# A change to a kernel

A Trainium2 kernel in raw Bass. Each change is traced through the code before it is run; then its result is given, and at the end why.

## The inputs

From the reference program:

~~~python
kernel_name = 'mk_decoder_preln_d1_seqx_r4_06ee3f'
~~~

The reference program's inputs, by name, type and shape:

~~~text
x: float32 [2, 1024, 256]
ctx_1024: float32 [2, 77, 256]
mask_BxS2_ik0: int32 [2, 77]
L0_attn_W_in: float32 [256, 4096]
L0_attn_b_in: float32 [4096]
L0_attn_W_out: float32 [1024, 256]
L0_attn_b_out: float32 [256]
L0_xattn_Wq: float32 [256, 256]
L0_xattn_bq: float32 [256]
L0_xattn_Wk: float32 [256, 256]
L0_xattn_bk: float32 [256]
L0_xattn_Wv: float32 [256, 256]
L0_xattn_bv: float32 [256]
L0_xattn_Wo: float32 [256, 256]
L0_xattn_bo: float32 [256]
L0_ffn_gate_w: float32 [8, 256]
L0_ffn_rms_w: float32 [256]
L0_ffn_W1: float32 [8, 704, 256]
L0_ffn_W2: float32 [8, 704, 256]
L0_ffn_W3: float32 [8, 256, 704]
~~~

## The kernel

This version passes the check below. Parts that the changes do not touch are left out, as marked.

~~~python
from contextlib import ExitStack
import concourse.bass as bass
from concourse import mybir
ALU = mybir.AluOpType
ACT = mybir.ActivationFunctionType
AX = mybir.AxisListType
F32 = mybir.dt.float32
F32R = mybir.dt.float32r
U32 = mybir.dt.uint32
P = 128
B, T, D = 2, 1024, 256
H, DH = 16, 64
DC = D // P
NT = B * T // P
SB = T // P
HALF = T // 2
G = B * H
PAIRS = G // 2
EPS_D, EPS_LN, EPS_RMS = 1e-4, 1e-5, 1e-6
XH, XD = 16, D // 16
KC = 77
HPB = 4
HPC = XH // DC
LOGITS = ((0, 0, 0, 6), (1, 0, 6, 2), (1, 2, 8, 4), (2, 0, 12, 4))
LBANKS = ((0, 0, 6), (1, 6, 6), (2, 12, 4))
E, DE = 8, 704
NC = -(-DE // P)
DEH = DE // 2
ET = 2 * NT + E
NEG = -1e9
C_ID, C_SEL, C_SCALE, C_ONE, C_LO, C_HM, C_IOTA, C_W = 0, 128, 192, 193, 194, 195, 203, 211
R_TRI, R_ONES, R_POS, R_TILE, R_STEP, R_EXCL, R_SIGN, R_TOK = 0, P, 2 * P, 3 * P, 3 * P + ET, 3 * P + ET + NT, 3 * P + ET + NT + 9 * E, 3 * P + ET + NT + 10 * E
R_W = R_TOK + NT
# ... lines 34 to 57 left out
def program(nc, x, ctx_t, mask, w_in, b_in, w_out, w_x, b_cols, rows_in, gate_w, w1, w2, w3, consts, r_consts, out):
    with ExitStack() as ctx:
        def sb(name, shape, dt=F32):
            return ctx.enter_context(nc.sbuf_tensor(name, shape, dt))
        def psum(name, shape, dt=F32):
            return ctx.enter_context(nc.psum_tensor(name, shape, dt))
        def sem(name):
            return ctx.enter_context(nc.semaphore(name))
        ps_s = psum("ps_s", [P, 2, T])
        ps_o = psum("ps_o", [P, T])
        ps_p = psum("ps_p", [P, T])
        h_t = nc.dram_tensor("h_t", [PAIRS, P, T], F32, kind="Internal").ap()
        y_rows = nc.dram_tensor("y_rows", [NT * P, D], F32, kind="Internal").ap()
        o_rows = nc.dram_tensor("o_rows", [ET * P, D], F32, kind="Internal").ap()
        cst = sb("cst", [P, C_W])
        x_sb = sb("x_sb", [P, NT, D])
        xn_t = sb("xn_t", [P, DC, B * T])
# ... lines 75 to 78 left out
        w_head = sb("w_head", [P, 2, DC, 4 * DH])
        b_qk = sb("b_qk", [P, H])
        b_vg = sb("b_vg", [P, H])
        qk = sb("qk", [P, T])
# ... lines 83 to 89 left out
        vg = sb("vg", [P, 2, T])
        v_aug = sb("v_aug", [P, 2, SB, P])
        wts = sb("wts", [P, 2, SB, T])
        rinv = sb("rinv", [P, T])
        g_r = sb("g_r", [P, T])
        h_pair = sb("h_pair", [P, T])
        eps_d = sb("eps_d", [P, 1])
        eps_ln = sb("eps_ln", [P, 1])
        w_o = sb("w_o", [P, H // 2, D])
        w_x_sb = sb("w_x_sb", [P, 4, DC, D])
        ctx_sb = sb("ctx_sb", [P, DC, B * KC])
        b_qk_x = sb("b_qk_x", [P, 2 * DC])
# ... lines 102 to 134 left out
        room = wts[:].rearrange("p a b t -> p (a b t)")
        room_at = [0]
        def take(n):
            room_at[0] += n
            return room[:, room_at[0] - n:room_at[0]]
# ... lines 140 to 142 left out
        w_end = room_at[0]
# ... lines 144 to 146 left out
        h_sb = take(2 * DE).rearrange("p (s n) -> p s n", s=2)
        h_tt = take(2 * NC * P).rearrange("p (s n t) -> p s n t", s=2, n=NC)
        o_sb = take(2 * D).rearrange("p (s d) -> p s d", s=2)
        room_at[0] = w_end
        oh_lo = take(2 * NT * P).rearrange("p (r s) -> p r s", s=P)
        oh_hi = take(2 * NT * ET).rearrange("p (r e) -> p r e", e=ET)
        rc = take(R_W)
# ... lines 154 to 171 left out
        names = ("x_in", "c_in", "stats_ok", "aggr_ok", "std_ok", "rstd_ok", "xn_ok", "tr_ok", "xnt_ok",
                 "w_even", "w_odd", "qk_proj", "vg_proj", "norm_mm", "v_turned", "s_ready", "av_done",
                 "qk_ok", "hi_ok", "vg_ok", "norms_ok", "norms_hi_ok", "split_ok", "v_ok", "max_ok", "h_ok",
                 "sq_ok", "gr_ok", "sqrt_ok", "ln_ok", "w_ok", "rln_ok", "r_ok", "h_out", "eps_ok",
                 "kv_mm", "k_ok", "kv_ok", "mask_ok", "xb_ok",
                 "ht_in", "y_mm", "pt_mm", "xt_mm", "avx_mm", "q_mm", "ot_mm", "lg_mm", "out_mm", "yt_mm", "gl_mm",
                 "x1_ok", "st_ok", "mv_ok", "xn2_ok", "xnt2_ok", "ptd_ok", "den_ok", "o_ok", "qt_ok", "ot_ok", "l_ok",
# ... lines 179 to 185 left out
        S_ = type("Sems", (), s)
# ... lines 187 to 189 left out
        def rs_rows(par):
            return slice(64, 128) if par == 0 else slice(0, 64)
        def v_rows(par):
            return slice(0, 64) if par == 0 else slice(64, 128)
        @block.sync
        def _(sp):
            sp.dma_start(x_sb[:], x.rearrange("b (n p) d -> p (b n) d", p=P)).then_inc(S_.x_in, 16)
            sp.dma_start(cst[:], consts).then_inc(S_.c_in, 16)
            sp.dma_start(b_qk[:], b_in[0]).then_inc(S_.c_in, 16)
            sp.dma_start(b_vg[:], b_in[1]).then_inc(S_.c_in, 16)
            for c in range(DC):
                sp.dma_start(ctx_sb[:, c], ctx_t[c * P:(c + 1) * P]).then_inc(S_.c_in, 16)
            for k in range(4):
                sp.dma_start(w_x_sb[:, k], w_x[k].rearrange("(c p) n -> p c n", p=P)).then_inc(S_.c_in, 16)
            sp.dma_start(b_qk_x[:], b_cols).then_inc(S_.c_in, 16)
            for k in range(4):
                sp.dma_start(brow[:, k], rows_in[k:k + 1].partition_broadcast(P)).then_inc(S_.c_in, 16)
            sp.dma_start(mask_i[:], mask.partition_broadcast(P)).then_inc(S_.c_in, 16)
            sp.dma_start(gate_sb[:], gate_w.rearrange("(c p) e -> p c e", p=P)).then_inc(S_.c_in, 16)
            sp.dma_start(w_o[:], w_out.rearrange("(q p) n -> p q n", p=P)).then_inc(S_.c_in, 16)
            def load_head(col, par):
                src = w_in.rearrange("(c p) n -> p c n", p=P)[:, :, bass.ds(col, 4 * DH)]
                sp.dma_start(w_head[:, par], src).then_inc((S_.w_even, S_.w_odd)[par], 16)
            def store_pair(p):
                sp.wait_ge(S_.x_in, 16)
                sp.wait_ge(S_.h_ok, 2 * p + 2)
                sp.dma_start(h_t[bass.ds(p, 1)].rearrange("a p t -> p (a t)"), h_pair[:]).then_inc(S_.h_out, 16)
            load_head(0, 0)
            load_head(4 * DH, 1)
            for b in range(B):
                p0 = b * H // 2
                with sp.Fori(max(p0, 1), p0 + H // 2) as p:
                    for par in range(2):
                        sp.wait_ge(S_.vg_proj, 2 * p + par - 1)
                        load_head(((p - p0) * 2 + par) * 4 * DH, par)
                    store_pair(p - 1)
            store_pair(PAIRS - 1)
            sp.wait_ge(S_.h_out, 16 * PAIRS)
            def load_tile(i):
                src = h_t.rearrange("(b q) p t -> b p q t", b=B)[bass.ds((i >> 3) & 1, 1), :, :, bass.ds((i & 7) * P, P)]
                sp.dma_start(h_tile, src.rearrange("b p q t -> p (b q) t")).then_inc(S_.ht_in, 16)
            def store_rows(i):
                sp.wait_ge(S_.x_in, 16)
                sp.wait_ge(S_.y_ok, i + 1)
                sp.dma_start(y_rows[bass.ds(i * P, P)], y_n).then_inc(S_.yr_out, 16)
            def load_expert(e, slot):
                for k, w in enumerate((w1, w2)):
                    sp.dma_start(w12[:, slot, k], w[bass.ds(e, 1)].rearrange("e (c p) n -> p (e c) n", p=P)).then_inc(S_.e_in, 16)
                sp.dma_start(w3_sb[:, slot, 0:NC - 1], w3[bass.ds(e, 1), 0:(NC - 1) * P].rearrange(
                    "e (n p) d -> p (e n) d", p=P)).then_inc(S_.e_in, 16)
                sp.dma_start(w3_sb[0:DE - (NC - 1) * P, slot, NC - 1], w3[bass.ds(e, 1), (NC - 1) * P:DE].rearrange(
                    "e p d -> p (e d)")).then_inc(S_.e_in, 16)
            load_tile(0)
            sp.wait_ge(S_.av_done, G)
            sp.dma_start(rc, r_consts).then_inc(S_.rc_in, 16)
            load_expert(0, 0)
            sp.wait_ge(S_.e_in, 64)
# ... lines 247 to 269 left out
            sp.wait_ge(S_.done, 64)
        @block.tensor
        def _(pe):
            pe.wait_ge(S_.c_in, 272)
            for b in range(B):
                for c in range(DC):
                    for cc in range(DC):
# ... lines 277 to 292 left out
                    mm.then_inc(S_.tr_ok, 1)
            pe.wait_ge(S_.xnt_ok, NT // 4 * DC)
            pe.wait_ge(S_.kv_ok, 1)
            def project(g, p, par, first):
                tok = ((p >> 3) & 1) * T
                pe.wait_ge((S_.w_even, S_.w_odd)[par], 16 * (p + 1))
                if not first:
                    pe.wait_ge(S_.v_ok, g)
                for th in range(2):
                    for c in range(DC):
                        mm = pe.matmul(ps_p[:, th * HALF:(th + 1) * HALF], w_head[:, par, c, 0:P],
                                       xn_t[:, c, bass.ds(tok + th * HALF, HALF)], start=c == 0, stop=c == DC - 1)
                mm.then_inc(S_.qk_proj, 1)
                pe.wait_ge(S_.qk_ok, g + 1)
                for th in range(2):
                    for c in range(DC):
                        mm = pe.matmul(ps_p[:, th * HALF:(th + 1) * HALF], w_head[:, par, c, P:2 * P],
                                       xn_t[:, c, bass.ds(tok + th * HALF, HALF)], start=c == 0, stop=c == DC - 1)
                mm.then_inc(S_.vg_proj, 1)
                pe.wait_ge(S_.vg_ok, g + 1)
                pe.wait_ge(S_.sq_ok, g + 1)
                for th in range(2):
                    mm = pe.matmul(ps_p[64:128, th * HALF:(th + 1) * HALF], cst[:, C_SEL:C_SEL + 64],
                                   qk_sq[:, th * HALF:(th + 1) * HALF], start=True, stop=True)
                mm.then_inc(S_.norm_mm, 1)
                pe.wait_ge(S_.c_in, 272)
                pe.wait_ge(S_.norms_ok, g + 1)
                for b in range(SB):
                    mm = pe.transpose(ps_p[:, b * DH:(b + 1) * DH], vg[0:64, par, b * P:(b + 1) * P],
                                      cst[0:64, C_ID:C_ID + 64])
                mm.then_inc(S_.v_turned, 1)
            def distances(g, b, first):
                if b == 0:
                    pe.wait_ge(S_.split_ok, g + 1)
                if not first or b >= 2:
                    pe.wait_ge(S_.max_ok, 8 * g + b - 1)
                for th in range(2):
                    t = slice(th * HALF, (th + 1) * HALF)
                    pe.matmul(ps_s[:, b % 2, t], ka[:, b * P:(b + 1) * P], qa[:, t], start=True, stop=False)
                    mm = pe.matmul(ps_s[:, b % 2, t], kb[:, b * P:(b + 1) * P], qb[:, t], start=False, stop=True)
                mm.then_inc(S_.s_ready, 1)
            def values(g, par, b, first):
                if b == 0:
                    pe.wait_ge(S_.v_ok, g + 1)
                    if not first:
                        pe.wait_ge(S_.h_ok, g)
                if b % 2 == 0:
                    pe.wait_ge(S_.w_ok, 4 * g + b // 2 + 1)
                for th in range(2):
                    t = slice(th * HALF, (th + 1) * HALF)
                    mm = pe.matmul(ps_o[:, t], v_aug[:, par, b, :], wts[:, par, b, t], start=b == 0, stop=b == SB - 1)
                if b == SB - 1:
                    mm.then_inc(S_.av_done, 1)
            def head(g, p, par, n):
                project(g, p, par, n == 0)
                for b in range(SB):
                    distances(g, b, n == 0)
                    if n >= 1:
                        values(g - 1, 1 - par, b, n == 1)
            head(0, 0, 0, 0)
            head(1, 0, 1, 1)
            with pe.Fori(1, PAIRS) as p:
                head(2 * p, p, 0, 2)
                head(2 * p + 1, p, 1, 2)
            for b in range(SB):
                values(G - 1, 1, b, False)
            bank_a, bank_b, bank_x = ps_o[:, 0:512], ps_o[:, 512:1024], ps_s[:, 1, 512:1024]
            def attn_out(i, part, n):
                if part == 0:
                    if n == 0:
                        pe.wait_ge(S_.h_ok, G)
                    else:
                        pe.wait_ge(S_.x1_ok, i)
                    pe.wait_ge(S_.ht_in, 16 * (i + 1))
                for q in range(part * H // 4, (part + 1) * H // 4):
                    mm = pe.matmul(bank_a[:, 0:D], h_tile[:, q, :], w_o[:, q, :], start=q == 0, stop=q == H // 2 - 1)
                if part:
                    mm.then_inc(S_.y_mm, 1)
# ... lines 371 to 379 left out
            def query(i):
                pe.wait_ge(S_.xnt2_ok, i + 1)
                for c in range(DC):
                    for cc in range(DC):
                        mm = pe.matmul(bank_b[:, c * P:(c + 1) * P], w_x_sb[:, 0, cc, c * P:(c + 1) * P], xn2_t[:, cc, :],
                                       start=cc == 0, stop=cc == DC - 1)
                mm.then_inc(S_.q_mm, 1)
# ... lines 387 to 415 left out
            def turn_o(i):
                pe.wait_ge(S_.o_ok, i + 1)
                for c in range(DC):
                    mm = pe.transpose(bank_x[:, c * P:(c + 1) * P], o_x.rearrange("p h d -> p (h d)")[:, c * P:(c + 1) * P], ident)
                mm.then_inc(S_.ot_mm, 1)
            def x_out(i):
                pe.wait_ge(S_.ot_ok, i + 1)
                for c in range(DC):
                    mm = pe.matmul(bank_x[:, 0:D], o_t[:, c, :], w_x_sb[:, 3, c, :], start=c == 0, stop=c == DC - 1)
                mm.then_inc(S_.out_mm, 1)
            def turn_y(i, queries):
                pe.wait_ge(S_.y_ok, i + 1)
                if queries:
                    pe.wait_ge(S_.qt_ok, i + 3)
                for c in range(DC):
                    mm = pe.transpose(bank_b[:, c * P:(c + 1) * P], y_n[:, c * P:(c + 1) * P], ident)
                mm.then_inc(S_.yt_mm, 1)
            def gates(i):
                pe.wait_ge(S_.yt_ok, i + 1)
                for c in range(DC):
                    mm = pe.matmul(bank_b[:, 0:E], y_tile[:, c, :], gate_sb[:, c, :], start=c == 0, stop=c == DC - 1)
                mm.then_inc(S_.gl_mm, 1)
            def step(t, n, s1=True, s2=True, s3=True, s4=True):
                if s3:
                    turn_p(t - 2, 0, n - 2)
                    turn_p(t - 2, 1, n - 2)
                if s2:
                    turn_x(t - 1, n - 1)
                if s3:
                    turn_p(t - 2, 2, n - 2)
                    turn_p(t - 2, 3, n - 2)
                if s2:
                    query(t - 1)
                    logits(t - 1, n - 1)
                if s3:
                    x_values(t - 2, n - 2)
                if s1:
                    attn_out(t, 0, n)
                if s4:
                    turn_y(t - 3, s2)
                if s3:
                    turn_o(t - 2)
                if s1:
                    attn_out(t, 1, n)
                if s4:
                    gates(t - 3)
                if s3:
                    x_out(t - 2)
# ... lines 464 to 496 left out
                                       w12[:, bass.ds(slot, 1), k, c, j * DEH:(j + 1) * DEH], start=c == 0, stop=c == DC - 1)
                mm.then_inc(S_.ug_mm, 1)
            def turn_h(i, par, lead):
                pe.wait_ge(S_.c_in, 272)
                pe.wait_ge(S_.hm_ok, 2 * i + 2)
                for n in range(NC):
                    m = min(P, DE - n * P)
                    if n == 0 and not lead:
                        pe.wait_ge(S_.hta_ok, i)
                    if n == 4 and not lead:
                        pe.wait_ge(S_.htd_ok, i)
                    mm = pe.transpose(ps_p[0:m, n * P:(n + 1) * P], h_sb[:, par, n * P:n * P + m], ident)
                    if n == 3:
                        mm.then_inc(S_.th_a, 1)
                mm.then_inc(S_.th_b, 1)
# ... lines 512 to 521 left out
            def slot_of(i):
                return pe.value_load(tab_i[0:1, bass.ds(ET + i, 1)], min_val=0, max_val=1)
# ... lines 524 to 549 left out
        def _(dve):
# ... lines 551 to 572 left out
                dve.wait_ge(S_.tr_ok, k + 1)
                dve.tensor_copy(xn_t[:, c, n * 512:(n + 1) * 512],
                                ps_s[:, (k % 4) // 2, (k % 2) * 512:(k % 2) * 512 + 512]).then_inc(S_.xnt_ok, 1)
            dve.wait_ge(S_.c_in, 272)
            dve.tensor_scalar(mask_f[:].rearrange("p b k -> p (b k)"), mask_i[:], NEG, None, ALU.mult)
            dve.wait_ge(S_.kv_mm, 1)
            for b in range(B):
# ... lines 580 to 588 left out
                vv = dve.tensor_tensor(v_x[:, b, :, 0:XD], ps_p[0:KC, HALF + b * D:HALF + (b + 1) * D].rearrange("p (h d) -> p h d", d=XD),
                                       brow[0:KC, 1].rearrange("p (h d) -> p h d", d=XD), ALU.add)
            vv.then_inc(S_.kv_ok, 1)
            def prepare(g, p, par, n):
                first = n == 0
                hd = (p & (H // 2 - 1)) * 2 + par
                dve.wait_ge(S_.qk_proj, g + 1)
                if not first:
                    dve.wait_ge(S_.sq_ok, g)
                    dve.wait_ge(S_.s_ready, 8 * g)
                dve.tensor_scalar(qk[:], ps_p[:], b_qk[:, bass.ds(hd, 1)], cst[:, C_SCALE:C_SCALE + 1],
                                  ALU.add, ALU.mult).then_inc(S_.qk_ok, 1)
                dve.wait_ge(S_.qk_ok, g + 1)
                dve.tensor_copy(qa[0:64], qk[0:64])
                dve.tensor_copy(ka[64:128], qk[64:128]).then_inc(S_.hi_ok, 1)
                dve.tensor_copy(qb[0:64], qk[0:64])
                dve.tensor_copy(ka[0:64], qk[64:128])
                dve.wait_ge(S_.hi_ok, g + 1)
                dve.tensor_tensor(qa[64:128], qk[0:64], qa[0:64], ALU.subtract)
                dve.tensor_tensor(kb[0:64], qk[64:128], ka[64:128], ALU.subtract)
                dve.wait_ge(S_.vg_proj, g + 1)
                if n >= 2:
                    dve.wait_ge(S_.gr_ok, g - 1)
                dve.tensor_scalar(vg[:, par], ps_p[:], b_vg[:, bass.ds(hd, 1)], None, ALU.add).then_inc(S_.vg_ok, 1)
                dve.wait_ge(S_.norm_mm, g + 1)
                dve.tensor_scalar(norms[64:128], ps_p[64:128], cst[64:128, C_ONE:C_ONE + 1], None,
                                  ALU.add).then_inc(S_.norms_ok, 1)
                dve.wait_ge(S_.norms_ok, g + 1)
                dve.tensor_copy(norms_hi[64:128], norms[64:128]).then_inc(S_.norms_hi_ok, 1)
                dve.wait_ge(S_.norms_hi_ok, g + 1)
                dve.scalar_tensor_tensor(out=qb[64:96], in0=norms_hi[64:96].bitcast(F32), scalar=cst[64:96, C_LO:C_LO + 1],
                                         in1=norms[64:96], op0=ALU.mult, op1=ALU.add)
                dve.scalar_tensor_tensor(out=kb[64:96], in0=norms_hi[96:128].bitcast(F32), scalar=cst[96:128, C_LO:C_LO + 1],
                                         in1=norms[96:128], op0=ALU.mult, op1=ALU.add).then_inc(S_.split_ok, 1)
                dve.wait_ge(S_.v_turned, g + 1)
                dve.tensor_copy(v_aug[:, par, :, v_rows(par)],
                                ps_p[:, 0:SB * DH].rearrange("p (b d) -> p b d", d=DH)).then_inc(S_.v_ok, 1)
            def guard(g, par, b):
                dve.wait_ge(S_.s_ready, 8 * g + b + 1)
                dve.tensor_scalar(wts[:, par, b, :], ps_s[:, b % 2, :], 0.0, None, ALU.max).then_inc(S_.max_ok, 1)
            def gate(g, p, par, first):
                dve.wait_ge(S_.gr_ok, g + 1)
                if par == 0 and not first:
                    dve.wait_ge(S_.h_out, 16 * p)
                dve.tensor_tensor(h_pair[v_rows(par)], ps_o[v_rows(par)], g_r[64:128], ALU.mult).then_inc(S_.h_ok, 1)
            def head(g, p, par, n):
                prepare(g, p, par, n)
                if n >= 2:
                    gate(g - 2, p - 1, par, False if not isinstance(p, int) else p == 1)
                for b in range(SB):
                    guard(g, par, b)
            head(0, 0, 0, 0)
            head(1, 0, 1, 1)
            head(2, 1, 0, 2)
            head(3, 1, 1, 2)
            with dve.Fori(2, PAIRS) as p:
                head(2 * p, p, 0, 2)
                head(2 * p + 1, p, 1, 2)
            gate(G - 2, PAIRS - 1, 0, False)
            gate(G - 1, PAIRS - 1, 1, False)
            bank_a, bank_b, bank_x = ps_o[:, 0:512], ps_o[:, 512:1024], ps_s[:, 1, 512:1024]
            def xt(i):
                return x_sb[:, bass.ds(i, 1), :].rearrange("p a d -> p (a d)")
            def residual(i, n):
# ... lines 653 to 655 left out
                else:
                    dve.wait_ge(S_.x1b_ok, i)
                dve.tensor_tensor(x1s[:], xt(i), bank_a[:, 0:D], ALU.add).then_inc(S_.x1_ok, 1)
                dve.wait_ge(S_.x1_ok, i + 1)
                dve.bn_stats(st2[:, 0, :], x1s[:]).then_inc(S_.st_ok, 1)
# ... lines 661 to 665 left out
            def norm_x(i, n):
                dve.wait_ge(S_.r1_ok, i + 1)
                dve.wait_ge(S_.mv_ok, i + 1)
                if n >= 1:
                    dve.wait_ge(S_.xt_mm, i)
                dve.tensor_scalar(xn2, x1s[:], mv2[:, 0, 0:1], r2[:, 0:1], ALU.subtract, ALU.mult).then_inc(S_.xn2_ok, 1)
            def copy_xt(i):
                dve.wait_ge(S_.xt_mm, i + 1)
                dve.tensor_copy(xn2_t.rearrange("p c t -> p (c t)"), bank_b[:, 0:D]).then_inc(S_.xnt2_ok, 1)
            def copy_q(i):
                dve.wait_ge(S_.q_mm, i + 1)
                for c in range(DC):
                    q = dve.tensor_scalar(q_t[:, c], bank_b[:, c * P:(c + 1) * P], b_qk_x[:, c:c + 1], XD ** -0.5, ALU.add, ALU.mult)
                q.then_inc(S_.qt_ok, 1)
# ... lines 680 to 694 left out
            def probs_t(i, k, n):
                dve.wait_ge(S_.pt_mm, 4 * i + k + 1)
                if n >= 1:
                    dve.wait_ge(S_.avx_mm, i)
                dve.tensor_copy(p_t[:, HPB * k:HPB * (k + 1), :].rearrange("p h t -> p (h t)"),
                                ps_p[0:KC, HALF:2 * HALF]).then_inc(S_.ptd_ok, 1)
            def divide(i):
                dve.wait_ge(S_.avx_mm, i + 1)
                av = bank_x[:, 0:XH * (XD + 1)].rearrange("p (h d) -> p h d", d=XD + 1)
                dve.reciprocal(den[:], av[:, :, XD]).then_inc(S_.den_ok, 1)
                dve.wait_ge(S_.den_ok, i + 1)
                dve.tensor_tensor(o_x, av[:, :, 0:XD], den[:].unsqueeze(2).broadcast_to([P, XH, XD]), ALU.mult).then_inc(S_.o_ok, 1)
            def copy_o(i):
                dve.wait_ge(S_.ot_mm, i + 1)
                dve.tensor_copy(o_t.rearrange("p c t -> p (c t)"), bank_x[:, 0:D]).then_inc(S_.ot_ok, 1)
# ... lines 710 to 717 left out
            def moments2(i):
                dve.wait_ge(S_.xb_ok, 1)
                dve.wait_ge(S_.st2_ok, i + 1)
                dve.bn_aggr(mv2[:, 1, :], st2[:, 1, :]).then_inc(S_.mv2_ok, 1)
            def norm_x2(i, n):
                dve.wait_ge(S_.r2_ok, i + 1)
                if n >= 1:
                    dve.wait_ge(S_.base_ok, i)
                dve.tensor_scalar(xin, x2s[:], mv2[:, 1, 0:1], r2[:, 1:2], ALU.subtract, ALU.mult).then_inc(S_.xin_ok, 1)
            def expert_in(i, n):
                dve.wait_ge(S_.r3_ok, i + 1)
                if n >= 1:
                    dve.wait_ge(S_.yr_out, 16 * i)
                dve.scalar_tensor_tensor(out=y_n, in0=xin, scalar=r2[:, 2:3], in1=brow[:, 3], op0=ALU.mult,
                                         op1=ALU.mult).then_inc(S_.y_ok, 1)
            def copy_y(i):
                dve.wait_ge(S_.yt_mm, i + 1)
                dve.tensor_copy(y_tile.rearrange("p c t -> p (c t)"), bank_b[:, 0:D]).then_inc(S_.yt_ok, 1)
            def copy_gates(i):
                dve.wait_ge(S_.gl_mm, i + 1)
                dve.tensor_copy(gl[:, bass.ds(i, 1), :].rearrange("p a e -> p (a e)"), bank_b[:, 0:E]).then_inc(S_.gl_ok, 1)
            def step(t, n, s1=True, s2=True, s3=True, s4=True):
                if s3:
                    probs_t(t - 2, 1, n - 2)
                if s2:
                    copy_xt(t - 1)
                if s4:
                    norm_x2(t - 3, n - 3)
                if s3:
                    probs_t(t - 2, 3, n - 2)
                if s2:
                    copy_q(t - 1)
                if s4:
                    expert_in(t - 3, n - 3)
                if s2:
                    mask_max(t - 1, n - 1)
                if s3:
                    divide(t - 2)
                if s4:
                    copy_y(t - 3)
                if s3:
                    copy_o(t - 2)
                if s1:
                    residual(t, n)
                if s4:
                    copy_gates(t - 3)
                if s3:
                    residual2(t - 2, n - 2)
                if s1:
                    norm_x(t, n)
                if s3:
                    moments2(t - 2)
# ... lines 770 to 851 left out
            def copy_in(i, par, n):
                dve.wait_ge(S_.yt2_mm, i + 1)
                if n >= 2:
                    dve.wait_ge(S_.ug_mm, 2 * i - 2)
                dve.tensor_copy(y_tt[:, par].rearrange("p c t -> p (c t)"), ps_o[:, 0:D]).then_inc(S_.ytt_ok, 1)
            def gated(i, par, j, n):
                dve.wait_ge(S_.silu_ok, 2 * i + j + 1)
                if j == 0 and n >= 2:
                    dve.wait_ge(S_.th_b, i - 1)
                t = slice(j * DEH, (j + 1) * DEH)
                dve.tensor_tensor(h_sb[:, par, t], s_up[:, t], ps_s[:, 1, j * HALF:j * HALF + DEH], ALU.mult).then_inc(S_.hm_ok, 1)
# ... lines 863 to 869 left out
            def expert_tile(i, par, n, last=False):
                gated(i, par, 0, n)
                if n >= 1:
                    copy_h(i - 1, 1 - par, n - 1)
                gated(i, par, 1, n)
                if not last:
                    copy_in(i + 1, 1 - par, n + 1)
# ... lines 877 to 889 left out
            for c in range(4):
                dve.wait_ge((S_.og0, S_.og1, S_.og2, S_.og3)[c], 16 * 2 * NT // 4)
                for k in range(2):
                    for i in range(c * NT // 4, (c + 1) * NT // 4):
                        q = dve.scalar_tensor_tensor(out=x_sb[:, i], in0=o_tok[:, k, i], scalar=pw[:, 3 + k, i:i + 1],
                                                     in1=x_sb[:, i], op0=ALU.mult, op1=ALU.add)
                    q.then_inc(S_.sum_ok if k == 0 else S_.acc_ok, 1)
                    if k == 0:
                        dve.wait_ge(S_.sum_ok, c + 1)
        @block.scalar
        def _(act):
            act.wait_ge(S_.eps_ok, 1)
            act.wait_ge(S_.aggr_ok, 1)
            act.activation(std[:], mean_var[:, :, 1], ACT.Sqrt, bias=eps_ln[:, 0:1]).then_inc(S_.std_ok, 1)
            def chunk(par, c):
                return wts[:, par, 2 * c:2 * c + 2, :].rearrange("p b t -> p (b t)")
            def rows(g, par, first):
                act.wait_ge(S_.av_done, g + 1)
                if not first:
                    act.wait_ge(S_.gr_ok, g)
                act.activation(rinv[64:128], ps_o[rs_rows(par)], ACT.Ln, bias=eps_d[rs_rows(par), 0:1]).then_inc(S_.rln_ok, 1)
                act.wait_ge(S_.rln_ok, g + 1)
                act.activation(rinv[64:128], rinv[64:128], ACT.Exp, scale=-1.0).then_inc(S_.r_ok, 1)
            def head(g, par, n):
                for c in range(4):
                    act.wait_ge(S_.max_ok, 8 * g + 2 * c + 2)
                    act.activation(chunk(par, c), chunk(par, c), ACT.Sqrt).then_inc(S_.sqrt_ok, 1)
                act.preload_act_table_set("natural_log_exp_and_others")
                if n >= 1:
                    rows(g - 1, 1 - par, n == 1)
                def ln(c):
                    act.wait_ge(S_.sqrt_ok, 4 * g + c + 1)
                    act.activation(chunk(par, c), chunk(par, c), ACT.Ln, bias=eps_d[:, 0:1]).then_inc(S_.ln_ok, 1)
                def exp(c):
                    act.wait_ge(S_.ln_ok, 4 * g + c + 1)
                    act.activation(chunk(par, c), chunk(par, c), ACT.Exp, scale=-2.0).then_inc(S_.w_ok, 1)
                ln(0)
                for c in range(4):
                    if c < 3:
                        ln(c + 1)
                    exp(c)
            head(0, 0, 0)
            head(1, 1, 1)
            with act.Fori(1, PAIRS) as p:
                head(2 * p, 0, 2)
                head(2 * p + 1, 1, 2)
            rows(G - 1, 1, False)
            def probs_t(i, k, n):
                act.wait_ge(S_.pt_mm, 4 * i + k + 1)
                if n >= 1:
                    act.wait_ge(S_.avx_mm, i)
                act.activation(p_t[:, HPB * k:HPB * (k + 1), :].rearrange("p h t -> p (h t)"), ps_p[0:KC, 0:HALF],
                               ACT.Copy).then_inc(S_.pta_ok, 1)
            def rstd_of(i, src, dst, scale, eps, logged, ready):
                act.activation(dst, src, ACT.Ln, bias=eps[:, 0:1], scale=scale).then_inc(logged, 1)
                act.wait_ge(logged, i + 1)
                act.activation(dst, dst, ACT.Exp, scale=-0.5).then_inc(ready, 1)
            def step(t, n, s1=True, s2=True, s3=True, s4=True):
                if s3:
                    probs_t(t - 2, 0, n - 2)
                if s4:
                    i = t - 3
                    act.wait_ge(S_.mv2_ok, i + 1)
                    if n >= 4:
                        act.wait_ge(S_.xin_ok, i)
                    rstd_of(i, mv2[:, 1, 1:2], r2[:, 1:2], 1.0, eps_ln, S_.lr2, S_.r2_ok)
                if s3:
                    probs_t(t - 2, 2, n - 2)
                if s4:
                    act.wait_ge(S_.xin_ok, i + 1)
                    if n >= 4:
                        act.wait_ge(S_.y_ok, i)
                    act.activation(sq_junk, xin, ACT.Square, accum_out=r2[:, 3:4]).then_inc(S_.ms_ok, 1)
                    act.wait_ge(S_.ms_ok, i + 1)
                    rstd_of(i, r2[:, 3:4], r2[:, 2:3], 1.0 / D, eps_rms, S_.lr3, S_.r3_ok)
                if s2:
                    act.wait_ge(S_.sub_ok, t)
                    act.activation(lg, lg, ACT.Exp).then_inc(S_.exp_ok, 1)
                if s1:
                    act.wait_ge(S_.mv_ok, t + 1)
                    if n >= 1:
                        act.wait_ge(S_.xn2_ok, t)
                    rstd_of(t, mv2[:, 0, 1:2], r2[:, 0:1], 1.0, eps_ln, S_.lr1, S_.r1_ok)
# ... lines 973 to 980 left out
            def silu(i, j, n):
                act.wait_ge(S_.ug_mm, 2 * i + j + 1)
                if n >= 1:
                    act.wait_ge(S_.hm_ok, 2 * i + j - 1)
                act.activation(s_up[:, j * DEH:(j + 1) * DEH], ps_s[:, 0, j * HALF:j * HALF + DEH],
                               ACT.Silu).then_inc(S_.silu_ok, 1)
            def copy_h(i, par, n):
                act.wait_ge(S_.th_a, i + 1)
                if n >= 2:
                    act.wait_ge(S_.w3_mm, i - 1)
                act.activation(h_tt[:, par, 0:4].rearrange("p n t -> p (n t)"), ps_p[:, 0:4 * P], ACT.Copy).then_inc(S_.hta_ok, 1)
            def copy_out(i, par, k, n):
                act.wait_ge(S_.w3_mm, i + 1)
                if n >= 2:
                    act.wait_ge((S_.os_even, S_.os_odd)[par], 16 * k)
                act.activation(o_sb[:, par], ps_o[:, HALF:HALF + D], ACT.Copy).then_inc(S_.o_ok2, 1)
# ... lines 997 to 1013 left out
        def _(pool):
            def squares(g, first, gated=True):
                pool.wait_ge(S_.qk_ok, g + 1)
                if not first:
                    pool.wait_ge(S_.norm_mm, g)
                if gated:
                    pool.wait_ge(S_.gr_ok, g - 2)
                pool.tensor_tensor(qk_sq[:], qk[:], qk[:], ALU.mult).then_inc(S_.sq_ok, 1)
            def gate_rows(g, par, first, after):
                pool.wait_ge(S_.r_ok, g + 1)
                pool.wait_ge(S_.sq_ok, after)
                if not first:
                    pool.wait_ge(S_.h_ok, g)
                pool.tensor_tensor(g_r[64:128], vg[64:128, par], rinv[64:128], ALU.mult).then_inc(S_.gr_ok, 1)
            pool.wait_ge(S_.xn_ok, 1)
            pool.wait_ge(S_.c_in, 272)
            pool.tensor_tensor(x_sb[:], x_sb[:], brow[:, 0:1].broadcast_to([P, NT, D]), ALU.add).then_inc(S_.xb_ok, 1)
            squares(0, True, gated=False)
            squares(1, False, gated=False)
            squares(2, False, gated=False)
            gate_rows(0, 0, True, 3)
            squares(3, False)
            gate_rows(1, 1, False, 4)
            with pool.Fori(2, PAIRS) as p:
                for par in range(2):
                    squares(2 * p + par, False)
                    gate_rows(2 * p + par - 2, par, False, 2 * p + par + 1)
            gate_rows(G - 2, 0, False, G)
            gate_rows(G - 1, 1, False, G)
            def step(t, s1=True, s2=True, s4=True):
                if s4:
                    i = t - 3
                    x2 = x_sb[:, bass.ds(i, 1), :].rearrange("p a d -> p (a d)")
                    pool.wait_ge(S_.xin_ok, i + 1)
                    pool.tensor_tensor(x2, x2s[:], xin, ALU.add).then_inc(S_.base_ok, 1)
                if s2:
                    pool.wait_ge(S_.lmax_ok, t)
                    pool.tensor_tensor(lg, lg, lmax[:].unsqueeze(2).broadcast_to([P, XH, KC]), ALU.subtract).then_inc(S_.sub_ok, 1)
                if s1:
                    x1 = x_sb[:, bass.ds(t, 1), :].rearrange("p a d -> p (a d)")
                    pool.wait_ge(S_.xn2_ok, t + 1)
                    pool.tensor_tensor(x1, x1s[:], brow[:, 2], ALU.add).then_inc(S_.x1b_ok, 1)
# ... lines 1056 to 1074 left out
            def store(k, par):
                i = 2 * k + par
                pool.wait_ge(S_.tab_ok, 1)
                pool.wait_ge(S_.o_ok2, i + 1)
                pool.dma_start(o_rows[bass.ds(i * P, P)], o_sb[:, par]).then_inc((S_.os_even, S_.os_odd)[par], 16)
# ... lines 1080 to 1096 left out
def kernel(x, ctx_1024, mask_BxS2_ik0, L0_attn_W_in, L0_attn_b_in, L0_attn_W_out, L0_attn_b_out,
# ... lines 1098 to 1122 left out
    args = [nc.dram_tensor(f"in_{n}", v.shape, mybir.dt.from_np(v.dtype), kind="ExternalInput").ap() for n, v in laid_out.items()]
    out = nc.dram_tensor("out_y", (B, T, D), F32, kind="ExternalOutput").ap()
# ... lines 1125 to 1128 left out
~~~

## The check

Each version is built for the chip and then run in the instruction-level simulator with its race detector on. The run must end, and the outputs must be finite and agree with the reference within bounds. A version can fail by a data race, a semaphore race, a deadlock, NaN or inf, wrong values, a read of memory that it has not written, or a refusal by the build. The simulator fills memory that was never written with NaN and refuses most reads of bytes that still belong to an earlier tile.

## Change 1, to the kernel above

~~~diff
--- before.py
+++ after.py
@@ -90,12 +90,12 @@
         vg = sb("vg", [P, 2, T])
         v_aug = sb("v_aug", [P, 2, SB, P])
         wts = sb("wts", [P, 2, SB, T])
+        o_raw = sb("o_raw", [P, T])
         rinv = sb("rinv", [P, T])
         g_r = sb("g_r", [P, T])
         h_pair = sb("h_pair", [P, T])
         eps_d = sb("eps_d", [P, 1])
         eps_ln = sb("eps_ln", [P, 1])
-        w_o = sb("w_o", [P, H // 2, D])
         w_x_sb = sb("w_x_sb", [P, 4, DC, D])
         ctx_sb = sb("ctx_sb", [P, DC, B * KC])
         b_qk_x = sb("b_qk_x", [P, 2 * DC])
@@ -147,6 +147,7 @@
         h_sb = take(2 * DE).rearrange("p (s n) -> p s n", s=2)
         h_tt = take(2 * NC * P).rearrange("p (s n t) -> p s n t", s=2, n=NC)
         o_sb = take(2 * D).rearrange("p (s d) -> p s d", s=2)
+        w_o = room[:, w_end:w_end + H // 2 * D].rearrange("p (q n) -> p q n", n=D)
         room_at[0] = w_end
         oh_lo = take(2 * NT * P).rearrange("p (r s) -> p r s", s=P)
         oh_hi = take(2 * NT * ET).rearrange("p (r e) -> p r e", e=ET)
@@ -172,7 +173,7 @@
         names = ("x_in", "c_in", "stats_ok", "aggr_ok", "std_ok", "rstd_ok", "xn_ok", "tr_ok", "xnt_ok",
                  "w_even", "w_odd", "qk_proj", "vg_proj", "norm_mm", "v_turned", "s_ready", "av_done",
                  "qk_ok", "hi_ok", "vg_ok", "norms_ok", "norms_hi_ok", "split_ok", "v_ok", "max_ok", "h_ok",
-                 "sq_ok", "gr_ok", "sqrt_ok", "ln_ok", "w_ok", "rln_ok", "r_ok", "h_out", "eps_ok",
+                 "sq_ok", "gr_ok", "sqrt_ok", "ln_ok", "w_ok", "rln_ok", "r_ok", "h_out", "eps_ok", "oraw_ok", "wo_in",
                  "kv_mm", "k_ok", "kv_ok", "mask_ok", "xb_ok",
                  "ht_in", "y_mm", "pt_mm", "xt_mm", "avx_mm", "q_mm", "ot_mm", "lg_mm", "out_mm", "yt_mm", "gl_mm",
                  "x1_ok", "st_ok", "mv_ok", "xn2_ok", "xnt2_ok", "ptd_ok", "den_ok", "o_ok", "qt_ok", "ot_ok", "l_ok",
@@ -206,7 +207,6 @@
                 sp.dma_start(brow[:, k], rows_in[k:k + 1].partition_broadcast(P)).then_inc(S_.c_in, 16)
             sp.dma_start(mask_i[:], mask.partition_broadcast(P)).then_inc(S_.c_in, 16)
             sp.dma_start(gate_sb[:], gate_w.rearrange("(c p) e -> p c e", p=P)).then_inc(S_.c_in, 16)
-            sp.dma_start(w_o[:], w_out.rearrange("(q p) n -> p q n", p=P)).then_inc(S_.c_in, 16)
             def load_head(col, par):
                 src = w_in.rearrange("(c p) n -> p c n", p=P)[:, :, bass.ds(col, 4 * DH)]
                 sp.dma_start(w_head[:, par], src).then_inc((S_.w_even, S_.w_odd)[par], 16)
@@ -223,6 +223,8 @@
                         sp.wait_ge(S_.vg_proj, 2 * p + par - 1)
                         load_head(((p - p0) * 2 + par) * 4 * DH, par)
                     store_pair(p - 1)
+            sp.wait_ge(S_.av_done, G)
+            sp.dma_start(w_o, w_out.rearrange("(q p) n -> p q n", p=P)).then_inc(S_.wo_in, 16)
             store_pair(PAIRS - 1)
             sp.wait_ge(S_.h_out, 16 * PAIRS)
             def load_tile(i):
@@ -240,7 +242,6 @@
                 sp.dma_start(w3_sb[0:DE - (NC - 1) * P, slot, NC - 1], w3[bass.ds(e, 1), (NC - 1) * P:DE].rearrange(
                     "e p d -> p (e d)")).then_inc(S_.e_in, 16)
             load_tile(0)
-            sp.wait_ge(S_.av_done, G)
             sp.dma_start(rc, r_consts).then_inc(S_.rc_in, 16)
             load_expert(0, 0)
             sp.wait_ge(S_.e_in, 64)
@@ -270,7 +271,7 @@
             sp.wait_ge(S_.done, 64)
         @block.tensor
         def _(pe):
-            pe.wait_ge(S_.c_in, 272)
+            pe.wait_ge(S_.c_in, 256)
             for b in range(B):
                 for c in range(DC):
                     for cc in range(DC):
@@ -293,30 +294,31 @@
                     mm.then_inc(S_.tr_ok, 1)
             pe.wait_ge(S_.xnt_ok, NT // 4 * DC)
             pe.wait_ge(S_.kv_ok, 1)
-            def project(g, p, par, first):
+            def project(g, p, par, k):
                 tok = ((p >> 3) & 1) * T
+                for th in range(2):
+                    for c in range(DC):
+                        mm = pe.matmul(ps_p[:, th * HALF:(th + 1) * HALF], w_head[:, par, c, k * P:(k + 1) * P],
+                                       xn_t[:, c, bass.ds(tok + th * HALF, HALF)], start=c == 0, stop=c == DC - 1)
+                mm.then_inc((S_.qk_proj, S_.vg_proj)[k], 1)
+            def project_qk(g, p, par, first):
                 pe.wait_ge((S_.w_even, S_.w_odd)[par], 16 * (p + 1))
                 if not first:
                     pe.wait_ge(S_.v_ok, g)
-                for th in range(2):
-                    for c in range(DC):
-                        mm = pe.matmul(ps_p[:, th * HALF:(th + 1) * HALF], w_head[:, par, c, 0:P],
-                                       xn_t[:, c, bass.ds(tok + th * HALF, HALF)], start=c == 0, stop=c == DC - 1)
-                mm.then_inc(S_.qk_proj, 1)
+                project(g, p, par, 0)
+            def square_norms(g):
                 pe.wait_ge(S_.qk_ok, g + 1)
-                for th in range(2):
-                    for c in range(DC):
-                        mm = pe.matmul(ps_p[:, th * HALF:(th + 1) * HALF], w_head[:, par, c, P:2 * P],
-                                       xn_t[:, c, bass.ds(tok + th * HALF, HALF)], start=c == 0, stop=c == DC - 1)
-                mm.then_inc(S_.vg_proj, 1)
-                pe.wait_ge(S_.vg_ok, g + 1)
                 pe.wait_ge(S_.sq_ok, g + 1)
                 for th in range(2):
                     mm = pe.matmul(ps_p[64:128, th * HALF:(th + 1) * HALF], cst[:, C_SEL:C_SEL + 64],
                                    qk_sq[:, th * HALF:(th + 1) * HALF], start=True, stop=True)
                 mm.then_inc(S_.norm_mm, 1)
-                pe.wait_ge(S_.c_in, 272)
+            def project_vg(g, p, par):
                 pe.wait_ge(S_.norms_ok, g + 1)
+                project(g, p, par, 1)
+            def turn_v(g, par):
+                pe.wait_ge(S_.c_in, 256)
+                pe.wait_ge(S_.vg_ok, g + 1)
                 for b in range(SB):
                     mm = pe.transpose(ps_p[:, b * DH:(b + 1) * DH], vg[0:64, par, b * P:(b + 1) * P],
                                       cst[0:64, C_ID:C_ID + 64])
@@ -335,7 +337,7 @@
                 if b == 0:
                     pe.wait_ge(S_.v_ok, g + 1)
                     if not first:
-                        pe.wait_ge(S_.h_ok, g)
+                        pe.wait_ge(S_.oraw_ok, g)
                 if b % 2 == 0:
                     pe.wait_ge(S_.w_ok, 4 * g + b // 2 + 1)
                 for th in range(2):
@@ -343,24 +345,40 @@
                     mm = pe.matmul(ps_o[:, t], v_aug[:, par, b, :], wts[:, par, b, t], start=b == 0, stop=b == SB - 1)
                 if b == SB - 1:
                     mm.then_inc(S_.av_done, 1)
-            def head(g, p, par, n):
-                project(g, p, par, n == 0)
-                for b in range(SB):
+            def head(g, p, par, n, last=False):
+                distances(g, 0, n == 0)
+                distances(g, 1, n == 0)
+                project_vg(g, p, par)
+                for b in range(2, SB):
                     distances(g, b, n == 0)
+                    if b == SB - 2 and not last:
+                        project_qk(g + 1, p + par, 1 - par, False)
                     if n >= 1:
-                        values(g - 1, 1 - par, b, n == 1)
+                        values(g - 1, 1 - par, b - 2, n == 1)
+                    if b == 5:
+                        turn_v(g, par)
+                if not last:
+                    square_norms(g + 1)
+                if n >= 1:
+                    values(g - 1, 1 - par, SB - 2, False)
+                    values(g - 1, 1 - par, SB - 1, False)
+            project_qk(0, 0, 0, True)
+            square_norms(0)
             head(0, 0, 0, 0)
             head(1, 0, 1, 1)
-            with pe.Fori(1, PAIRS) as p:
+            with pe.Fori(1, PAIRS - 1) as p:
                 head(2 * p, p, 0, 2)
                 head(2 * p + 1, p, 1, 2)
+            head(G - 2, PAIRS - 1, 0, 2)
+            head(G - 1, PAIRS - 1, 1, 2, last=True)
             for b in range(SB):
                 values(G - 1, 1, b, False)
             bank_a, bank_b, bank_x = ps_o[:, 0:512], ps_o[:, 512:1024], ps_s[:, 1, 512:1024]
             def attn_out(i, part, n):
                 if part == 0:
                     if n == 0:
-                        pe.wait_ge(S_.h_ok, G)
+                        pe.wait_ge(S_.oraw_ok, G)
+                        pe.wait_ge(S_.wo_in, 16)
                     else:
                         pe.wait_ge(S_.x1_ok, i)
                     pe.wait_ge(S_.ht_in, 16 * (i + 1))
@@ -497,7 +515,7 @@
                                        w12[:, bass.ds(slot, 1), k, c, j * DEH:(j + 1) * DEH], start=c == 0, stop=c == DC - 1)
                 mm.then_inc(S_.ug_mm, 1)
             def turn_h(i, par, lead):
-                pe.wait_ge(S_.c_in, 272)
+                pe.wait_ge(S_.c_in, 256)
                 pe.wait_ge(S_.hm_ok, 2 * i + 2)
                 for n in range(NC):
                     m = min(P, DE - n * P)
@@ -573,7 +591,7 @@
                 dve.wait_ge(S_.tr_ok, k + 1)
                 dve.tensor_copy(xn_t[:, c, n * 512:(n + 1) * 512],
                                 ps_s[:, (k % 4) // 2, (k % 2) * 512:(k % 2) * 512 + 512]).then_inc(S_.xnt_ok, 1)
-            dve.wait_ge(S_.c_in, 272)
+            dve.wait_ge(S_.c_in, 256)
             dve.tensor_scalar(mask_f[:].rearrange("p b k -> p (b k)"), mask_i[:], NEG, None, ALU.mult)
             dve.wait_ge(S_.kv_mm, 1)
             for b in range(B):
@@ -589,15 +607,17 @@
                 vv = dve.tensor_tensor(v_x[:, b, :, 0:XD], ps_p[0:KC, HALF + b * D:HALF + (b + 1) * D].rearrange("p (h d) -> p h d", d=XD),
                                        brow[0:KC, 1].rearrange("p (h d) -> p h d", d=XD), ALU.add)
             vv.then_inc(S_.kv_ok, 1)
-            def prepare(g, p, par, n):
-                first = n == 0
-                hd = (p & (H // 2 - 1)) * 2 + par
+            def head_of(p, par):
+                return (p & (H // 2 - 1)) * 2 + par
+            def copy_qk(g, p, par, first):
                 dve.wait_ge(S_.qk_proj, g + 1)
                 if not first:
                     dve.wait_ge(S_.sq_ok, g)
+                dve.tensor_scalar(qk[:], ps_p[:], b_qk[:, bass.ds(head_of(p, par), 1)], cst[:, C_SCALE:C_SCALE + 1],
+                                  ALU.add, ALU.mult).then_inc(S_.qk_ok, 1)
+            def split(g, first):
+                if not first:
                     dve.wait_ge(S_.s_ready, 8 * g)
-                dve.tensor_scalar(qk[:], ps_p[:], b_qk[:, bass.ds(hd, 1)], cst[:, C_SCALE:C_SCALE + 1],
-                                  ALU.add, ALU.mult).then_inc(S_.qk_ok, 1)
                 dve.wait_ge(S_.qk_ok, g + 1)
                 dve.tensor_copy(qa[0:64], qk[0:64])
                 dve.tensor_copy(ka[64:128], qk[64:128]).then_inc(S_.hi_ok, 1)
@@ -606,10 +626,7 @@
                 dve.wait_ge(S_.hi_ok, g + 1)
                 dve.tensor_tensor(qa[64:128], qk[0:64], qa[0:64], ALU.subtract)
                 dve.tensor_tensor(kb[0:64], qk[64:128], ka[64:128], ALU.subtract)
-                dve.wait_ge(S_.vg_proj, g + 1)
-                if n >= 2:
-                    dve.wait_ge(S_.gr_ok, g - 1)
-                dve.tensor_scalar(vg[:, par], ps_p[:], b_vg[:, bass.ds(hd, 1)], None, ALU.add).then_inc(S_.vg_ok, 1)
+            def split_norms(g):
                 dve.wait_ge(S_.norm_mm, g + 1)
                 dve.tensor_scalar(norms[64:128], ps_p[64:128], cst[64:128, C_ONE:C_ONE + 1], None,
                                   ALU.add).then_inc(S_.norms_ok, 1)
@@ -620,9 +637,18 @@
                                          in1=norms[64:96], op0=ALU.mult, op1=ALU.add)
                 dve.scalar_tensor_tensor(out=kb[64:96], in0=norms_hi[96:128].bitcast(F32), scalar=cst[96:128, C_LO:C_LO + 1],
                                          in1=norms[96:128], op0=ALU.mult, op1=ALU.add).then_inc(S_.split_ok, 1)
+            def copy_vg(g, p, par, n):
+                dve.wait_ge(S_.vg_proj, g + 1)
+                if n >= 2:
+                    dve.wait_ge(S_.gr_ok, g - 1)
+                dve.tensor_scalar(vg[:, par], ps_p[:], b_vg[:, bass.ds(head_of(p, par), 1)], None, ALU.add).then_inc(S_.vg_ok, 1)
+            def copy_v(g, par):
                 dve.wait_ge(S_.v_turned, g + 1)
                 dve.tensor_copy(v_aug[:, par, :, v_rows(par)],
                                 ps_p[:, 0:SB * DH].rearrange("p (b d) -> p b d", d=DH)).then_inc(S_.v_ok, 1)
+            def copy_values(g):
+                dve.wait_ge(S_.av_done, g + 1)
+                dve.tensor_copy(o_raw[:], ps_o[:]).then_inc(S_.oraw_ok, 1)
             def guard(g, par, b):
                 dve.wait_ge(S_.s_ready, 8 * g + b + 1)
                 dve.tensor_scalar(wts[:, par, b, :], ps_s[:, b % 2, :], 0.0, None, ALU.max).then_inc(S_.max_ok, 1)
@@ -630,22 +656,38 @@
                 dve.wait_ge(S_.gr_ok, g + 1)
                 if par == 0 and not first:
                     dve.wait_ge(S_.h_out, 16 * p)
-                dve.tensor_tensor(h_pair[v_rows(par)], ps_o[v_rows(par)], g_r[64:128], ALU.mult).then_inc(S_.h_ok, 1)
-            def head(g, p, par, n):
-                prepare(g, p, par, n)
+                dve.tensor_tensor(h_pair[v_rows(par)], o_raw[v_rows(par)], g_r[64:128], ALU.mult).then_inc(S_.h_ok, 1)
+            def head(g, p, par, n, last=False):
                 if n >= 2:
-                    gate(g - 2, p - 1, par, False if not isinstance(p, int) else p == 1)
+                    copy_values(g - 2)
                 for b in range(SB):
                     guard(g, par, b)
+                    if b == 4:
+                        copy_vg(g, p, par, n)
+                        if n >= 2:
+                            gate(g - 2, p - 1, par, False if not isinstance(p, int) else p == 1)
+                    if b == 5:
+                        copy_v(g, par)
+                    if b == SB - 2 and not last:
+                        copy_qk(g + 1, p + par, 1 - par, False)
+                if not last:
+                    split(g + 1, False)
+                    split_norms(g + 1)
+            copy_qk(0, 0, 0, True)
+            split(0, True)
+            split_norms(0)
             head(0, 0, 0, 0)
             head(1, 0, 1, 1)
             head(2, 1, 0, 2)
             head(3, 1, 1, 2)
-            with dve.Fori(2, PAIRS) as p:
+            with dve.Fori(2, PAIRS - 1) as p:
                 head(2 * p, p, 0, 2)
                 head(2 * p + 1, p, 1, 2)
-            gate(G - 2, PAIRS - 1, 0, False)
-            gate(G - 1, PAIRS - 1, 1, False)
+            head(G - 2, PAIRS - 1, 0, 2)
+            head(G - 1, PAIRS - 1, 1, 2, last=True)
+            for par in range(2):
+                copy_values(G - 2 + par)
+                gate(G - 2 + par, PAIRS - 1, par, False)
             bank_a, bank_b, bank_x = ps_o[:, 0:512], ps_o[:, 512:1024], ps_s[:, 1, 512:1024]
             def xt(i):
                 return x_sb[:, bass.ds(i, 1), :].rearrange("p a d -> p (a d)")
@@ -904,10 +946,10 @@
             def chunk(par, c):
                 return wts[:, par, 2 * c:2 * c + 2, :].rearrange("p b t -> p (b t)")
             def rows(g, par, first):
-                act.wait_ge(S_.av_done, g + 1)
+                act.wait_ge(S_.oraw_ok, g + 1)
                 if not first:
                     act.wait_ge(S_.gr_ok, g)
-                act.activation(rinv[64:128], ps_o[rs_rows(par)], ACT.Ln, bias=eps_d[rs_rows(par), 0:1]).then_inc(S_.rln_ok, 1)
+                act.activation(rinv[64:128], o_raw[rs_rows(par)], ACT.Ln, bias=eps_d[rs_rows(par), 0:1]).then_inc(S_.rln_ok, 1)
                 act.wait_ge(S_.rln_ok, g + 1)
                 act.activation(rinv[64:128], rinv[64:128], ACT.Exp, scale=-1.0).then_inc(S_.r_ok, 1)
             def head(g, par, n):
@@ -915,8 +957,6 @@
                     act.wait_ge(S_.max_ok, 8 * g + 2 * c + 2)
                     act.activation(chunk(par, c), chunk(par, c), ACT.Sqrt).then_inc(S_.sqrt_ok, 1)
                 act.preload_act_table_set("natural_log_exp_and_others")
-                if n >= 1:
-                    rows(g - 1, 1 - par, n == 1)
                 def ln(c):
                     act.wait_ge(S_.sqrt_ok, 4 * g + c + 1)
                     act.activation(chunk(par, c), chunk(par, c), ACT.Ln, bias=eps_d[:, 0:1]).then_inc(S_.ln_ok, 1)
@@ -927,7 +967,11 @@
                 for c in range(4):
                     if c < 3:
                         ln(c + 1)
+                    if n >= 1 and c == 3:
+                        rows(g - 1, 1 - par, n == 1)
                     exp(c)
+                if n >= 1 and 3 == 4:
+                    rows(g - 1, 1 - par, n == 1)
             head(0, 0, 0)
             head(1, 1, 1)
             with act.Fori(1, PAIRS) as p:
@@ -1026,7 +1070,7 @@
                     pool.wait_ge(S_.h_ok, g)
                 pool.tensor_tensor(g_r[64:128], vg[64:128, par], rinv[64:128], ALU.mult).then_inc(S_.gr_ok, 1)
             pool.wait_ge(S_.xn_ok, 1)
-            pool.wait_ge(S_.c_in, 272)
+            pool.wait_ge(S_.c_in, 256)
             pool.tensor_tensor(x_sb[:], x_sb[:], brow[:, 0:1].broadcast_to([P, NT, D]), ALU.add).then_inc(S_.xb_ok, 1)
             squares(0, True, gated=False)
             squares(1, False, gated=False)
@@ -1034,11 +1078,15 @@
             gate_rows(0, 0, True, 3)
             squares(3, False)
             gate_rows(1, 1, False, 4)
-            with pool.Fori(2, PAIRS) as p:
+            squares(4, False)
+            with pool.Fori(2, PAIRS - 1) as p:
                 for par in range(2):
-                    squares(2 * p + par, False)
                     gate_rows(2 * p + par - 2, par, False, 2 * p + par + 1)
-            gate_rows(G - 2, 0, False, G)
+                    squares(2 * p + par + 1, False)
+            gate_rows(G - 4, 0, False, G - 1)
+            squares(G - 1, False)
+            for par in range(2):
+                gate_rows(G - 3 + par, 1 - par, False, G)
             gate_rows(G - 1, 1, False, G)
             def step(t, s1=True, s2=True, s4=True):
                 if s4:
~~~

### Trace

1. Hunks in order.
 - Buffers: `o_raw` [P, T] F32 is added. `w_o` loses its own buffer (8×256×4 = 8 KiB) and becomes a view of `room` (the `wts` bytes) at `w_end`, 2048 floats.
 - Semaphores: `oraw_ok` and `wo_in` are added.
 - Sync: the `w_o` load moves behind `av_done >= G`, which moves up from before `rc`.
 - `c_in` waits go from 272 to 256 on tensor, vector and pool.
 - Tensor: `project` is split into qk, norms, vg and turn. `values` lags by two blocks and waits `oraw_ok`. The last pair is peeled. `attn_out` waits `oraw_ok` and `wo_in`.
 - Vector: `prepare` is split in pieces, `copy_values` moves ps_o to `o_raw`, and `gate` reads `o_raw`.
 - Scalar: `rows` reads `o_raw` and moves before `exp(3)`.
 - Pool: `squares` runs one head ahead.

2. `c_in` count. The loads are cst 1, b_qk 1, b_vg 1, ctx 2, w_x 4, b_qk_x 1, brow 4, mask 1, gate 1, which makes 16, so 16×16 = 256. All printed waits say 256. The removed load made the old 272.

3. Does `w_o` land on live `wts`? `sp.wait_ge(S_.av_done, G)` precedes the DMA. The last `values` reads `wts` before that increment, and its `w_ok` waits cover ACT's writes. `rc` starts after `oh_lo` (4096 floats) and `oh_hi`, so it lies beyond `w_o`'s 2048. Lines 144-146 and `router_constants` are left out, so whether `oh_lo` or another view is written while `w_o` is live is not visible. The reader waits `wo_in >= 16`. Space falls by 4 KiB net.

4. Weight loads. `project_qk(g + 1, p + par, 1 - par)` for g=1 (p=0, par=1) is head 2, pair 1, slot 0, and it waits `w_even >= 32`. SP loads that after `vg_proj >= 1`, so head 0 has used the slot. For g=29, p=14 it is head 30, pair 15, and it waits `w_even >= 256`. SP's p=15 trip supplies it after `store_pair(13)`, which needs `h_ok >= 28`. That is `gate(27)`, in DVE head 29 at b=4, while PE can stall only later, at b=6 of head 29. No cycle arises there.

5. ps_p order for head g. The qk projection waits `v_ok >= g`, norms wait `qk_ok`, vg waits `norms_ok`, turn waits `vg_ok`, and `copy_v` ends the chain. Each write follows the read of its predecessor. DVE at b=4 waits `vg_proj`, which PE issued after distances 1. PE's distances 5 needs `max_ok >= 8g + 4`, given by guard 3. The two engines interleave without waiting on each other's later work.

6. ps_o and `wts` reuse. `values(g, 0)` waits `oraw_ok >= g`, so head g-1 has been copied out. `copy_values(g - 2)` waits `av_done >= g - 1` before DVE's guards overwrite `wts[:, par]` and before `copy_v` overwrites `v_aug[:, par]`. For g=2 the wait is 1, for g=31 it is 30. The moved wait replaces the ordering formerly reached through the gate.

7. Could ACT and PE lock at `exp(3)`? ACT head g-1 stops in `rows(g - 2)` for `oraw_ok >= g - 1`, which comes at the start of DVE head g. Reaching that needs `norm_mm` for head g, and PE issues `square_norms(g)` before `values(g - 2, 6)` in head g-1. `values(g - 2, 7)` needs exp(3) of head g-2, already behind `rows(g - 3)`. The recursion goes down to head 0, where `n >= 1` is false.

8. Is `o_raw` overwritten while ACT reads it? `copy_values(g - 2)` waits `av_done >= g - 1`. That depends on `w_ok` of exp(3) of head g-2, issued after `rows(g - 3)` had waited `rln_ok`. `gate(g - 3)`, the other reader, lies earlier on the same DVE queue. In the tail, `copy_values(G - 1)` follows `gate(G - 2)` on that queue, and its `av_done >= 32` needs exp(3) of head 31, behind `rows(30)`.

9. Pool counts. It issues squares 0, 1, 2, gate 0, squares 3, gate 1, squares 4. Trip p=2 gives gate 2 (sq_ok 5), squares 5, gate 3 (6), squares 6. Trip p=14 gives gate 26 (29), squares 29, gate 27 (30), squares 30. Then come gate 28 (31), squares 31, and gates 29, 30, 31 (32). All 32 of each are present, and parities 0, 1, 0, 1 match.

10. Operands of the new instructions.
 - `copy_values`: PSUM in, SBUF out, all 128 partitions, F32. It is legal for the vector engine.
 - `rows`: one tensor input at `rs_rows`, with the bias at the same rows, on ScalarE.
 - `gate`: `dve.tensor_tensor(h_pair[v_rows(par)], o_raw[v_rows(par)], g_r[64:128], ALU.mult)`. Before, in0 was `ps_o`, in PSUM, so only one input was in SBUF. Now both are, since `o_raw = sb("o_raw", [P, T])` and `g_r = sb("g_r", [P, T])`.
 
 For par=0, `v_rows(0)` is `slice(0, 64)`: in0 starts at partition 0 and in1 at 64. For par=1 both start at 64.

11. Is that legal? The Trainium skill (VectorE: DVE Perf Modes) states that the compiler back end compares the start partitions of the SBUF inputs of `tensor_tensor` and refuses the instruction with NCC_IBIR297 when they differ. It also describes the chip hang that such an instruction can cause together with a later VectorE instruction.

12. Does the rest of the kernel respect that rule, so that the clash is peculiar to this line? `qa[64:128]` takes `qk[0:64]` and `qa[0:64]`, both at 0. `kb[0:64]` takes `qk[64:128]` and `ka[64:128]`, both at 64. The two `scalar_tensor_tensor` calls in `split_norms` keep in0, scalar and in1 at 64, or all three at 96. Pool's `gate_rows` has 64 and 64. Only the output moves across quadrants, so the line in `gate` is the one printed instruction with unequal SBUF input starts.

13. Is the offending form certainly emitted? `head(2, 1, 0, 2)` calls `gate(0, 0, 0, True)` with par=0. The loop body's `head(2 * p, p, 0, 2)` and the tail's par=0 emit it too. Each slice is a Python constant, so the starts are static and visible to the build.

14. Weighing. Semaphore counts, buffer reuse and wait cycles all hold on the printed lines. The hidden `oh_lo` timing is open. The fault in `gate` at par=0 needs no schedule: two SBUF inputs at partitions 0 and 64 are present in the instruction stream before anything runs. The forecast is that the build will refuse the kernel at that `tensor_tensor`.

Verdict before the run: the build refuses it (chance of passing: 6 in 100).

### Result

The version failed with a data race.

~~~text
RaceCondition: Single-core race (core 0)
WRITE(o_raw) without proper synchronization with prior op READ(o_raw) which is DVE instruction #807, but this WRITE is only synchronized with DVE instructions through #806.
Prior Instruction I-3088 : DVE TensorTensor wait:S[h_out]>=240 out=[dt.float32@h_pair_set:[[1024, 64], [1, 1024]]] in=[dt.float32@o_raw_set:[[1024, 64], [1, 1024]], dt.float32@g_r_set+65536:[[1024, 64], [1, 1024]]] op=AluOpType.mult  update:S[h_ok]++1
Current Instruction I-3090 : DVE TensorCopy wait:S[av_done]>=32 out=[dt.float32@o_raw_set:[[1024, 128], [1, 1024]]] in=[dt.float32@ps_o_set:[[1024, 128], [1, 1024]]]  update:S[oraw_ok]++1
~~~

## Trying a fix

The message pairs I-3090, the `o_raw` write of `copy_values(31)` waiting `av_done>=32`, with I-3088, DVE #807, the `o_raw` read of `gate(30)` waiting `h_out>=240`. Step 8 let queue order separate them, but the check wants a completion signal. `av_done` 32 comes from `values(31)`, behind `exp(3)` of head 31, which follows `rows(30)`. That waits `oraw_ok >= 31`, raised by `copy_values(30)`, #806, just before the gate. Nothing waited for carries the gate's own increment, `h_ok` 31. The change's tail loop set this off. In the heads, `split`'s `hi_ok` wait falls between a gate and the next copy; before `copy_values(30)`, `max_ok` through PE's distances and `av_done` covers `gate(29)`. The repair can supply `h_ok >= g` before the tail's copies; the ordering is missing before `copy_values(31)`.

~~~diff
--- before.py
+++ after.py
@@ -687,4 +687,5 @@
             head(G - 1, PAIRS - 1, 1, 2, last=True)
             for par in range(2):
+                dve.wait_ge(S_.h_ok, G - 2 + par)
                 copy_values(G - 2 + par)
                 gate(G - 2 + par, PAIRS - 1, par, False)
~~~

Before `copy_values(31)` the new wait asks for `h_ok >= 31`, the increments of gates 0 to 30, so the reported read has completed. Before `copy_values(30)` it asks for 30, already issued by head 31. Both counts come from earlier DVE instructions, so no cycle is added, and no space is used. The remaining risk is a fault hidden behind this one, chiefly `w_o` sharing bytes with `oh_lo`, whose writers are in left-out lines. Chance of passing: 87 in 100.

The patched version passed the check.

The run confirms the tail pair as the fault and shows none behind it; it was not made on a chip. The patch cures: `h_ok >= 31` names the earlier read's own increment. It gives up only starting `copy_values(31)` before `gate(30)` has completed. At par=0 the wait for 30 repeats an order already established, so it is not proven needed. The check asks for no other place to be mended. The writers of `oh_lo`, which shares bytes with `w_o`, stay unseen in left-out lines; for them only the passing run speaks.

## Why change 1 failed

Issue order on the vector queue does not order a rewrite after an earlier read: that rule is the message's own. Before the change the gate read `ps_o`, and PE's `pe.wait_ge(S_.h_ok, g)` in `values` kept the next overwrite behind it. The change gave that wait to `oraw_ok`, which speaks for the copy but not for the gate that follows it.

Chip harm is unclear: by the Trainium skill's model the second copy is not held, and its measured same-engine staleness is read-after-write. Both operations stream the same columns upward, so the write would likely trail.

The trace in hindsight. Step 8 went wrong: "`copy_values(G - 1)` follows `gate(G - 2)` on that queue" closed the pair on issue order. The code itself waits on vector's own increments, as in `dve.wait_ge(S_.qk_ok, g + 1)`. Listing the waits between the tail's two calls would have shown none on `h_ok`. The same step's "`gate(g - 3)`, the other reader, lies earlier on the same DVE queue" reached a true result for a false reason; a wait on a later vector increment orders it.

Step 14 forecast, from the rule quoted in step 11, that this check's build would refuse the kernel. The result disproves that, though steps 10 to 13 read the operands and the page correctly: the instruction was built with `g_r_set+65536`, which is partition 64. The Trainium skill (VectorE: DVE Perf Modes) still names NCC_IBIR297 for that operand pair, so page and result differ. The patched version keeps those operands, so by that page the compiler back end would still refuse them, which neither run shows. Step 14's claim that "buffer reuse" holds on the printed lines was false as well, since it rests on step 8.

To carry over. When a change stages data in a single buffer written and read by the same vector queue, find for each rewrite a wait that proves the last read done, and recheck the peeled tail, where the loop body's round trips through other engines and its waits on later vector increments can be missing.
